# A change to a kernel

A Trainium2 kernel in raw Bass. Each change is traced through the code before it is run; then its result is given, and at the end why.

## The inputs

From the reference program:

~~~python
kernel_name = 'mk_adj_preln_d4_adj_r2_e82a8a'
~~~

The reference program's inputs, by name, type and shape:

~~~text
x: float32 [4096, 128]
adj: float32 [4096, 4096]
L0_gnn_weight: float32 [128, 128]
L0_gnn_bias: float32 [128]
L1_gnn_W: float32 [128, 128]
L1_gnn_b: float32 [128]
L2_gnn_W: float32 [128, 128]
L2_gnn_b: float32 [128]
L3_gnn_W: float32 [128, 256]
L3_gnn_b: float32 [128]
~~~

## The kernel

This version passes the check below. Parts that the changes do not touch are left out, as marked.

~~~python
import concourse.bass as bass
from concourse import mybir
from contextlib import ExitStack
import math
import numpy as np
P = 128
class Chain:
    def __init__(self, engine, semaphore, per_round):
        self.engine, self.semaphore, self.per_round = engine, semaphore, per_round
    def start(self, n):
        self.base, self.k = n * self.per_round, 0
    def step(self, instruction, apart=None):
        self.k += 1
        instruction.then_inc(self.semaphore, 1)
        self.engine.wait_ge(self.semaphore, self.base + self.k)
        if apart is not None:
            apart()
    def end(self):
        assert self.k == self.per_round, (self.k, self.per_round)
def gnn_program(nc, x, adj, adjT, weights, bias_rows, bias0_col, h1_rows, out):
    f32, u32 = mybir.dt.float32, mybir.dt.uint32
    ALU, ACT, AX = mybir.AluOpType, mybir.ActivationFunctionType, mybir.AxisListType
    N, D = x.shape
    NT = N // P
    W = 512
    T = W // P
    NB = N // W
    NSLOT = 4
    KPS = NT // NSLOT
    TOPK = 32
    LN_EPS = 1e-5
    MAXNORM = float(np.float32(1.0 - 0.004))
    ART_MAX = math.atanh(MAXNORM)
    ART_CLIP = float(np.float32(1.0 - 1e-7))
    TINY = 1e-15
    TINY2 = TINY * TINY
    SERIES_BELOW = 0.1
    LOWEST = -3.4028234663852886e38
# ... lines 39 to 42 left out
    with ExitStack() as ctx:
        def sb(name, shape, dt=f32):
            return ctx.enter_context(nc.sbuf_tensor(name, shape, dt))
        def sem(name):
            return ctx.enter_context(nc.semaphore(name))
        ring = sb("ring", [P, NSLOT, KPS, W])
        resid = sb("resid", [P, NT, D])
        xa = sb("xa", [P, NT, D])
# ... lines 51 to 79 left out
        ps = [ctx.enter_context(nc.psum_tensor(f"ps{b}", [P, W], f32)) for b in range(8)]
        BACK, HTP, WOUT, DOT = ps[2], ps[3], ps[4], ps[5]
# ... lines 82 to 84 left out
        slot_free = [sem(f"slot_free{s}") for s in range(NSLOT)]
        chain, bias_norm, bias_std, bias_tanh = sem("chain"), sem("bias_norm"), sem("bias_std"), sem("bias_tanh")
        hbc_ready, vcol_psum, vcol_ready = sem("hbc_ready"), sem("vcol_psum"), sem("vcol_ready")
        LN_KEYS = ("chain", "var", "std", "scale", "applied")
        ln = {k: sem(f"ln_{k}") for k in LN_KEYS}
        ln2 = {k: sem(f"ln2_{k}") for k in LN_KEYS}
        hTp_ready, hT_copied = sem("hTp_ready"), sem("hT_copied")
        wout_ready, wout_taken = sem("wout_ready"), sem("wout_taken")
        hnorm_done, mx_copied, mxnorm_done = sem("hnorm_done"), sem("mx_copied"), sem("mxnorm_done")
        mob = {k: (sem(f"mob_{k}_in"), sem(f"mob_{k}_out")) for k in ("norms", "ln_x", "tanh", "hn", "ln_h")}
        xa_scaled, xa_ready = sem("xa_scaled"), sem("xa_ready")
        acc_taken, back_ready, back_taken = sem("acc_taken"), sem("back_ready"), sem("back_taken")
        relu_ready = sem("relu_ready")
        p1_chain = sem("p1_chain")
        u_norms, u_std, vn_ready, vn_tanh = sem("u_norms"), sem("u_std"), sem("vn_ready"), sem("vn_tanh")
        x1_ready, hl_ready, hl_stored = sem("x1_ready"), sem("hl_ready"), sem("hl_stored")
        nat_in = [sem(f"nat_in{i}") for i in range(2)]
        top_chain, idx_ready = sem("top_chain"), sem("idx_ready")
        gathered = [sem(f"gathered{i}") for i in range(2)]
        gmax_ready, x2_ready = sem("gmax_ready"), sem("x2_ready")
        acc2_copied, y1_psum, y1_ready, xb_ready = sem("acc2_copied"), sem("y1_psum"), sem("y1_ready"), sem("xb_ready")
        silu_ready, x3_ready = sem("silu_ready"), sem("x3_ready")
        self_psum, self_ready, self_added = sem("self_psum"), sem("self_ready"), sem("self_added")
        h3_copied, out_ready, out_stored = sem("h3_copied"), sem("out_ready"), sem("out_stored")
        block = ctx.enter_context(nc.Block())
        def flat(ap):
            return ap.rearrange("p t c -> p (t c)")
        def blk(buf, b):
            return buf[:, b * T:(b + 1) * T, :] if isinstance(b, int) else buf[:, bass.ds(b * T, T), :]
        def tile(buf, t):
            return buf[:, t, :]
        def spread(row, count):
            return row.rearrange("p (o c) -> p o c", o=1).broadcast_to([P, count, D])
        def block_done(eng, product, b):
            eng.wait_ge(slot_free[NSLOT - 1], NB * product + b + 1)
        @block.sync
        def _(sp):
            sp.dma_start(resid[:, :, :], x_v).then_inc(x_in, 16)
            sp.dma_start(wt[:, :, :], weights.rearrange("w k c -> k w c")).then_inc(consts, 16)
            sp.dma_start(flat(bc[:, :, :]), bias_rows.partition_broadcast(P)).then_inc(consts, 16)
            sp.dma_start(b0c[:, :], bias0_col).then_inc(consts, 16)
            def load_blocks(product):
                with sp.Fori(0, NB) as b:
                    for s in range(NSLOT):
                        sp.wait_ge(slot_free[s], NB * product + b)
                        sp.dma_start(ring[:, s, :, :], adjT_slot[s][:, :, bass.ds(b * W, W)])\
                          .then_inc(slot_full[s], 16)
            load_blocks(0)
            with sp.Fori(0, NB) as r:
                for s in range(NSLOT):
                    sp.wait_ge(slot_free[s], NB + r)
                    sp.dma_start(ring[:, s, :, :].rearrange("p k i -> p (k i)"),
                                 adjT[bass.ds((r * NSLOT + s) * P, P), :]).then_inc(slot_full[s], 16)
            load_blocks(2)
            load_blocks(3)
        @block.tensor
        def _(pe):
            pe.wait_ge(id_ready, 1)
            pe.wait_ge(consts, 48)
            pe.wait_ge(hbc_ready, 1)
            nc.tensor.matmul(DOT[:, 8:9], wt[:, 1, :], hbc[:, :], start=True, stop=True).then_inc(vcol_psum, 1)
            pe.wait_ge(vcol_ready, 1)
            def transposes(dst, src, ready):
                for j in range(T):
                    last = nc.tensor.transpose(dst[:, j * P:(j + 1) * P], src(j), ident[:, :])
                last.then_inc(ready, 1)
            def weigh(dst, srcT, w, ready):
                for j in range(T):
                    last = nc.tensor.matmul(dst[:, j * P:(j + 1) * P], srcT[:, j * P:(j + 1) * P], wt[:, w, :],
                                            start=True, stop=True)
                if ready is not None:
                    last.then_inc(ready, 1)
            def h_transposed(n):
                pe.wait_ge(ln["applied"], n + 1)
                pe.wait_ge(hT_copied, n)
                transposes(HTP, lambda j: hblk[:, j, :], hTp_ready)
            with pe.Fori(0, NB) as g:
                h_transposed(g)
                pe.wait_ge(hT_copied, g + 1)
                pe.wait_ge(mx_copied, g)
                weigh(WOUT, hT, 0, None)
                for j in range(T):
                    last = nc.tensor.matmul(DOT[:, j:j + 1], hT[:, j * P:(j + 1) * P], vcol[:, :],
                                            start=True, stop=True)
                last.then_inc(wout_ready, 1)
            def product_block(b, bank, operand, product, operand_ready, steps, bank_waits):
                for s, v in bank_waits:
                    pe.wait_ge(s, v)
                for k in range(NT):
                    if k % KPS == 0:
                        pe.wait_ge(slot_full[k // KPS], 16 * (NB * product + b + 1))
                    if k % T == 0 and operand_ready is not None:
                        pe.wait_ge(operand_ready, k // T + 1)
                    last = nc.tensor.matmul(ps[bank][:, :], operand[:, k, :], ring[:, k // KPS, k % KPS, :],
                                            start=(k == 0), stop=(k == NT - 1))
                    if k % KPS == KPS - 1:
                        last.then_inc(slot_free[k // KPS], 1)
                    if k in steps:
                        steps[k]()
            def product_blocks(n0, product, operand, operand_ready, steps, bank_waits):
                product_block(0, 0, operand, product, operand_ready, {}, bank_waits)
                with pe.Fori(0, NB // 2 - 1) as i:
                    for d in (1, 2):
                        b = 2 * i + d
                        product_block(b, d % 2, operand, product, None, steps(b - 1), [(acc_taken, b + (n0 - 1))])
                product_block(NB - 1, 1, operand, product, None, steps(NB - 2), [(acc_taken, n0 + NB - 2)])
                for step in steps(NB - 1).values():
                    step()
            def u_back(b):
                pe.wait_ge(acc_taken, b + 1)
                pe.wait_ge(back_taken, b)
                transposes(BACK, lambda j: uT[:, 0, j * P:(j + 1) * P], back_ready)
            def h1_product(b):
                pe.wait_ge(hT_copied, NB + b + 1)
                pe.wait_ge(wout_taken, b)
                weigh(WOUT, hT, 2, wout_ready)
            def steps1(b):
                return {6: lambda: u_back(b), 20: lambda: h_transposed(b + NB), 26: lambda: h1_product(b)}
            pe.wait_ge(mx_copied, NB)
            product_blocks(0, 0, xa, xa_ready, steps1, [])
            pe.wait_ge(back_taken, NB)
            pe.wait_ge(hT_copied, 2 * NB)
            pe.wait_ge(wout_taken, NB)
            def product2(r, first, final):
                for s in range(NSLOT):
                    pe.wait_ge(ln2["applied"], r * NSLOT + s + 1)
                    pe.wait_ge(slot_full[s], 16 * (NB + r + 1))
                    for b in range(NB):
                        last = nc.tensor.matmul(ps[b][:, :], hk[:, s % 2, :], ring[:, s, b, :],
                                                start=(first and s == 0), stop=(final and s == NSLOT - 1))
                    last.then_inc(slot_free[s], 1)
            product2(0, True, False)
            with pe.Fori(1, NB - 1) as r:
                product2(r, False, False)
            product2(NB - 1, False, True)
            for b in range(NB):
                pe.wait_ge(acc2_copied, b + 1)
                weigh(ps[b], uT[:, b % 2, :], 3, y1_psum)
            def weigh_neighbours(n, w):
                pe.wait_ge(acc_taken, n + NB + 1)
                pe.wait_ge(wout_taken, n + NB)
                weigh(WOUT, uT[:, 0, :], w, wout_ready)
            def self_product(b):
                pe.wait_ge(hT_copied, 2 * NB + b + 1)
                pe.wait_ge(self_ready, b)
                weigh(BACK, hT, 4, self_psum)
            def steps3(b):
                return {6: lambda: weigh_neighbours(b, 3), 20: lambda: h_transposed(b + 2 * NB),
                        26: lambda: self_product(b)}
            product_blocks(NB, 2, xb, xb_ready, steps3, [(y1_ready, NB)])
            product_blocks(2 * NB, 3, xa, h3_copied, lambda b: {6: lambda: weigh_neighbours(b + NB, 5)},
                           [(acc_taken, 2 * NB - 1)])
        @block.scalar
        def _(act):
            act.wait_ge(bias_norm, 1)
# ... lines 240 to 242 left out
            def ln_std(n, s, width):
                act.wait_ge(s["var"], n + 1)
                nc.scalar.activation(lnv[:, 1, 0:width], lnv[:, 0, 0:width], ACT.Sqrt).then_inc(s["std"], 1)
                act.wait_ge(s["scale"], n + 1)
            def h_block(n, b):
                ln_std(n, ln, T)
                act.wait_ge(hTp_ready, n)
                for j in range(T):
                    last = nc.scalar.activation(hblk[:, j, :], tile(resid, b * T + j), ACT.Relu,
                                                bias=lnv[:, 3, j:j + 1], scale=lnv[:, 2, j:j + 1])
                last.then_inc(ln["applied"], 1)
            def hT_copy(n):
                act.wait_ge(hTp_ready, n + 1)
                nc.scalar.activation(hT[:, :], HTP[:, :], ACT.Copy).then_inc(hT_copied, 1)
            with act.Fori(0, NB) as g:
                act.wait_ge(hnorm_done, g)
                h_block(g, g)
                hT_copy(g)
                act.wait_ge(wout_ready, g + 1)
                nc.scalar.activation(flat(blk(xb, g)), WOUT[:, :], ACT.Copy)
                nc.scalar.activation(pn[:, 2, bass.ds(g * T, T)], DOT[:, 0:T], ACT.Copy).then_inc(mx_copied, 1)
            def function(key, dst, src, func):
                act.wait_ge(mob[key][0], 1)
                nc.scalar.activation(dst, src, func).then_inc(mob[key][1], 1)
# ... lines 267 to 270 left out
            function("ln_h", pv[:, 6:8, :], pv[:, 4:6, :], ACT.Ln)
            def acc_copy(product, b, bank):
                block_done(act, product, b)
                nc.scalar.activation(uT[:, 0, :], ps[bank][:, :], ACT.Copy).then_inc(acc_taken, 1)
            def after1(b, bank):
                act.wait_ge(back_ready, b)
                acc_copy(0, b, bank)
                act.wait_ge(back_ready, b + 1)
                act.wait_ge(x1_ready, b)
                nc.scalar.activation(flat(rblk[:, :, :]), BACK[:, :], ACT.Relu).then_inc(relu_ready, 1)
                for j in range(T):
                    last = nc.scalar.activation(sq_act[:, j, :], BACK[:, j * P:(j + 1) * P], ACT.Square,
                                                accum_out=nb2[:, 0, j:j + 1])
                last.then_inc(back_taken, 1)
                act.wait_ge(u_norms, b + 1)
                nc.scalar.activation(bv[:, 2:4, :], bv[:, 0:2, :], ACT.Sqrt).then_inc(u_std, 1)
                act.wait_ge(vn_ready, b + 1)
                nc.scalar.activation(bv[:, 7, :], bv[:, 6, :], ACT.Tanh).then_inc(vn_tanh, 1)
                h_block(b + NB, b)
                hT_copy(b + NB)
            with act.Fori(0, NB // 2) as i:
                after1(2 * i, 0)
                after1(2 * i + 1, 1)
            def nat_load(t, half):
                act.dma_start(nat[:, half, :], adj[bass.ds(t * P, P), :]).then_inc(nat_in[half], 16)
            def h2_tile(r, s):
                t = r * NSLOT + s
                ln_std(t, ln2, 1)
                if s >= 2:
                    act.wait_ge(slot_free[s - 2], NB + r + 1)
                else:
                    act.wait_ge(slot_free[s + 2], NB + r)
                nc.scalar.activation(hk[:, s % 2, :], tile(resid, t), ACT.Relu, bias=lnv[:, 3, 0:1],
                                     scale=lnv[:, 2, 0:1]).then_inc(ln2["applied"], 1)
            act.dma_start(nat[:, 0, :], adj[0:P, :]).then_inc(nat_in[0], 16)
            act.dma_start(nat[:, 1, :], adj[P:2 * P, :]).then_inc(nat_in[1], 16)
            with act.Fori(0, NB - 1) as r:
                for s in range(NSLOT):
                    act.wait_ge(idx_ready, r * NSLOT + s + 1)
                    nat_load(r * NSLOT + s + 2, s % 2)
                    h2_tile(r, s)
            for s in range(NSLOT):
                if s < 2:
                    act.wait_ge(idx_ready, NT - NSLOT + s + 1)
                    act.dma_start(nat[:, s, :], adj[(NT - 2 + s) * P:(NT - 1 + s) * P, :]).then_inc(nat_in[s], 16)
                h2_tile(NB - 1, s)
            def silu1(b):
                act.wait_ge(y1_ready, b + 1)
                nc.scalar.activation(blk(xb, b), (yblk, rblk)[b % 2][:, :, :], ACT.Silu).then_inc(xb_ready, 1)
            block_done(act, 1, NB - 1)
            for b in range(NB):
# ... lines 322 to 327 left out
            def after3(b, bank):
                act.wait_ge(wout_ready, 2 * NB + b)
                acc_copy(2, b, bank)
                act.wait_ge(wout_taken, b + NB + 1)
                nc.scalar.activation(rblk[:, :, :], yblk[:, :, :], ACT.Silu).then_inc(silu_ready, 1)
                act.wait_ge(h3_copied, b)
                h_block(b + 2 * NB, b)
                hT_copy(b + 2 * NB)
            act.wait_ge(y1_psum, NB)
# ... lines 337 to 344 left out
        def _(dve):
            V = nc.vector
# ... lines 347 to 349 left out
            def row_norm2(acc, a, j=0):
                return V.scalar_tensor_tensor(out=sq_dve[:, j, :], in0=a, scalar=1.0, in1=a,
                                              op0=ALU.mult, op1=ALU.mult, accum_out=acc)
            dve.wait_ge(consts, 48)
            go(row_norm2(bsc[:, 0:1], bc[:, 0, :]))
            V.tensor_scalar(bsc[:, 1:2], bsc[:, 0:1], TINY2, None, ALU.max).then_inc(bias_norm, 1)
            dve.wait_ge(bias_std, 1)
            V.tensor_scalar(bsc[:, 3:4], bsc[:, 2:3], TINY, None, ALU.max).then_inc(bias_std, 1)
            dve.wait_ge(bias_std, 2)
            go(V.reciprocal(bsc[:, 5:6], bsc[:, 3:4]))
            dve.wait_ge(bias_tanh, 1)
            go(V.scalar_tensor_tensor(out=bsc[:, 6:7], in0=bsc[:, 4:5], scalar=MAXNORM, in1=bsc[:, 5:6],
                                      op0=ALU.min, op1=ALU.mult))
            V.tensor_scalar(hbc[:, :], b0c[:, :], bsc[:, 6:7], None, ALU.mult).then_inc(hbc_ready, 1)
            go(V.tensor_scalar(hb[:, :], bc[:, 0, :], bsc[:, 6:7], None, ALU.mult))
            go(row_norm2(bsc[:, 7:8], hb[:, :]))
            dve.wait_ge(vcol_psum, 1)
            V.tensor_copy(vcol[:, :], DOT[:, 8:9]).then_inc(vcol_ready, 1)
            def apart():
                dve.sem_inc(spare_dve, 1)
            ln_chain = {id(s): Chain(dve, s["chain"], 3) for s in (ln, ln2)}
            def ln_stats(n, s, src):
                c, width = ln_chain[id(s)], len(src)
                c.start(n)
                apart()
                for j, a in enumerate(src):
                    last = V.bn_stats(stats[:, j, :], a)
                c.step(last, apart)
                for j in range(width):
                    last = V.bn_aggr(mv[:, j, :], stats[:, j, :])
                c.step(last)
                dve.wait_ge(s["applied"], n)
                V.tensor_scalar(lnv[:, 0, 0:width], mv[:, 0:width, 1], LN_EPS, None, ALU.add).then_inc(s["var"], 1)
                dve.wait_ge(s["std"], n + 1)
                c.step(V.reciprocal(lnv[:, 2, 0:width], lnv[:, 1, 0:width]))
                V.scalar_tensor_tensor(out=lnv[:, 3, 0:width], in0=mv[:, 0:width, 0], scalar=-1.0,
                                       in1=lnv[:, 2, 0:width], op0=ALU.mult, op1=ALU.mult).then_inc(s["scale"], 1)
                c.end()
            def resid_tiles(b):
                return [tile(resid, b * T + j) for j in range(T)]
            def h0_norms(g, before):
                dve.wait_ge(ln["applied"], g + 1)
                dve.wait_ge(mxnorm_done, before)
                for j in range(T):
                    last = row_norm2(pn[:, 0, bass.ds(g * T + j, 1)], hblk[:, j, :], j)
                last.then_inc(hnorm_done, 1)
            def mx_norms(g, before):
                dve.wait_ge(mx_copied, g + 1)
                dve.wait_ge(hnorm_done, before)
                dve.wait_ge(mxnorm_done, g)
                for j in range(T):
                    last = row_norm2(pn[:, 1, bass.ds(g * T + j, 1)], tile(xb, g * T + j), j)
                last.then_inc(mxnorm_done, 1)
            dve.wait_ge(x_in, 16)
            ln_stats(0, ln, resid_tiles(0))
# ... lines 405 to 407 left out
                h0_norms(g, g - 1)
                mx_norms(g - 1, g + 1)
            mx_norms(NB - 1, NB)
            dve.wait_ge(hnorm_done, NB)
            dve.wait_ge(mxnorm_done, NB)
            def col(i):
                return pv[:, i, :]
            def ts(dst, a, s1, op1, s2=None, op2=None):
                go(V.tensor_scalar(dst, a, s1, s2, op1, op2) if op2 is not None else
                   V.tensor_scalar(dst, a, s1, None, op1))
            def stt(dst, a, s, b, op1, op2):
                go(V.scalar_tensor_tensor(out=dst, in0=a, scalar=s, in1=b, op0=op1, op1=op2))
            def tt(dst, a, b, op):
                go(V.tensor_tensor(dst, a, b, op))
# ... lines 422 to 440 left out
            xn, mxn, ratio, s1, q, xy = col(8), col(9), col(10), col(11), pn[:, 1, :], col(14)
            V.tensor_scalar(pv[:, 0:2, :], pn[:, 0:2, :], TINY2, None, ALU.max).then_inc(mob["norms"][0], 1)
            dve.wait_ge(mob["norms"][1], 1)
            ts(pv[:, 8:10, :], pv[:, 2:4, :], TINY, ALU.max)
# ... lines 445 to 467 left out
            stt(col(16), col(17), hb2, col(16), ALU.mult, ALU.add)
            V.tensor_scalar(col(0), col(16), TINY2, None, ALU.max).then_inc(mob["hn"][0], 1)
            dve.wait_ge(mob["hn"][1], 1)
            ts(xn, col(1), TINY, ALU.max)
# ... lines 472 to 474 left out
            with dve.Fori(0, NB) as g:
# ... lines 476 to 480 left out
                for j in range(T):
                    last = V.scalar_tensor_tensor(out=tile(xa, g * T + j), in0=hb[:, :],
                                                  scalar=beta[:, bass.ds(g * T + j, 1)], in1=tile(xb, g * T + j),
                                                  op0=ALU.mult, op1=ALU.add)
                last.then_inc(xa_ready, 1)
            c1 = Chain(dve, p1_chain, 8)
            def after1(b):
                c1.start(b)
                un, rn, inv, delta, vn, th = (bv[:, i, :] for i in (2, 3, 4, 5, 6, 7))
                dve.wait_ge(relu_ready, b + 1)
                for j in range(T):
                    last = row_norm2(nb2[:, 1, j:j + 1], rblk[:, j, :], j)
                c1.step(last)
                dve.wait_ge(back_taken, b + 1)
                V.tensor_scalar(bv[:, 0:2, :], nb2[:, :, :], TINY2, None, ALU.max).then_inc(u_norms, 1)
                dve.wait_ge(u_std, b + 1)
                c1.step(V.tensor_scalar(un, un, TINY, None, ALU.max))
                c1.step(V.reciprocal(inv, un))
                c1.step(V.scalar_tensor_tensor(out=delta, in0=un, scalar=ART_MAX, in1=inv, op0=ALU.min, op1=ALU.mult))
                c1.step(V.tensor_tensor(vn, delta, rn, ALU.mult))
                V.tensor_scalar(vn, vn, TINY, None, ALU.max).then_inc(vn_ready, 1)
                dve.wait_ge(vn_ready, b + 1)
                c1.step(V.reciprocal(inv, vn))
                c1.step(V.tensor_tensor(inv, inv, delta, ALU.mult))
                dve.wait_ge(vn_tanh, b + 1)
                c1.step(V.scalar_tensor_tensor(out=inv, in0=th, scalar=MAXNORM, in1=inv, op0=ALU.min, op1=ALU.mult))
                for j in range(T):
                    last = V.scalar_tensor_tensor(out=tile(resid, b * T + j), in0=rblk[:, j, :], scalar=inv[:, j:j + 1],
                                                  in1=tile(resid, b * T + j), op0=ALU.mult, op1=ALU.add)
                last.then_inc(x1_ready, 1)
                dve.wait_ge(x1_ready, b + 1)
                ln_stats(b + NB, ln, resid_tiles(b))
                dve.wait_ge(wout_ready, b + NB + 1)
                dve.wait_ge(hl_stored, 16 * b)
                V.tensor_tensor(yblk[:, :, :], WOUT[:, :].rearrange("p (t c) -> p t c", c=D), spread(bc[:, 1, :], T),
                                ALU.add).then_inc(wout_taken, 1)
                c1.end()
            with dve.Fori(0, NB) as b:
                after1(b)
            ct = Chain(dve, top_chain, TOPK // 8 * 2 + (TOPK // 8 - 1))
            def search(i, half):
                t = 2 * i + half
                ct.start(t)
                dve.wait_ge(nat_in[half], 16 * (i + 1))
                if not isinstance(i, int) or i:
                    dve.wait_ge(gathered[half], 16 * TOPK * i)
                row = nat[:, half, :]
                apart()
                for r in range(TOPK // 8):
                    eight = slice(8 * r, 8 * r + 8)
                    ct.step(V.max(topv[:, eight], row), apart)
                    ct.step(V.max_index(topi[:, half, eight], topv[:, eight], row), apart)
                    if r < TOPK // 8 - 1:
                        ct.step(V.match_replace(row, topv[:, eight], row, LOWEST), apart)
                dve.sem_inc(idx_ready, 1)
                ct.end()
            def use_gathered(i, half):
                t = 2 * i + half
                dve.wait_ge(gathered[half], 16 * TOPK * (i + 1))
                V.tensor_reduce(gmax[:, :], gath[:, half, :].rearrange("p (s c) -> p c s", c=D), axis=AX.X,
                                op=ALU.max).then_inc(gmax_ready, 1)
                dve.wait_ge(gmax_ready, t + 1)
                V.tensor_tensor(tile(resid, t), tile(resid, t), gmax[:, :], ALU.add).then_inc(x2_ready, 1)
                dve.wait_ge(x2_ready, t + 1)
                ln_stats(t, ln2, [tile(resid, t)])
            search(0, 0)
            with dve.Fori(0, NT // 2 - 1) as i:
                search(i, 1)
                use_gathered(i, 0)
# ... lines 550 to 554 left out
            for b in range(NB):
                dve.wait_ge(y1_psum, b + 1)
                if b >= 2:
                    dve.wait_ge(xb_ready, b - 1)
                V.tensor_tensor((yblk, rblk)[b % 2][:, :, :], ps[b][:, :].rearrange("p (t c) -> p t c", c=D),
                                spread(bc[:, 2, :], T), ALU.add).then_inc(y1_ready, 1)
            def after3(b):
                dve.wait_ge(wout_ready, b + 2 * NB + 1)
                dve.wait_ge(self_added, b)
                V.tensor_tensor(yblk[:, :, :], WOUT[:, :].rearrange("p (t c) -> p t c", c=D), spread(bc[:, 2, :], T),
                                ALU.add).then_inc(wout_taken, 1)
                dve.wait_ge(silu_ready, b + 1)
                V.tensor_tensor(blk(resid, b), blk(resid, b), rblk[:, :, :], ALU.add).then_inc(x3_ready, 1)
                dve.wait_ge(x3_ready, b + 1)
                ln_stats(b + 2 * NB, ln, resid_tiles(b))
                dve.wait_ge(self_psum, b + 1)
                V.tensor_tensor(yblk[:, :, :], BACK[:, :].rearrange("p (t c) -> p t c", c=D), spread(bc[:, 3, :], T),
                                ALU.add).then_inc(self_ready, 1)
                dve.wait_ge(self_ready, b + 1)
                V.tensor_tensor(blk(resid, b), blk(resid, b), yblk[:, :, :], ALU.add).then_inc(self_added, 1)
            dve.wait_ge(xb_ready, NB)
            with dve.Fori(0, NB) as b:
                after3(b)
            dve.wait_ge(self_added, NB)
            with dve.Fori(0, NB) as b:
                dve.wait_ge(wout_ready, b + 3 * NB + 1)
                V.tensor_tensor(blk(xb, b), WOUT[:, :].rearrange("p (t c) -> p t c", c=D), blk(resid, b),
                                ALU.add).then_inc(wout_taken, 1)
        @block.gpsimd
        def _(pool):
            nc.gpsimd.memset(ident[:, :], 0.0).then_inc(id_zero, 1)
            pool.wait_ge(id_zero, 1)
            nc.gpsimd.affine_select(out=ident[:, :], in_=ident[:, :], compare_op=ALU.not_equal, fill=1.0, base=0,
                                    pattern=[[-1, P]], channel_multiplier=1).then_inc(id_ready, 1)
            with pool.Fori(0, NB) as b:
                pool.wait_ge(wout_taken, b + 1)
                pool.dma_start(h1_v[:, bass.ds(b * T, T), :], yblk[:, :, :]).then_inc(hl_stored, 16)
            pool.wait_ge(hl_stored, 16 * NB)
            with pool.Fori(0, NT // 2) as i:
                for half in range(2):
                    pool.wait_ge(idx_ready, 2 * i + half + 1)
                    pool.wait_ge(x2_ready, 2 * i)
                    pool.sem_inc(spare_pool, 1)
                    for k in range(TOPK):
                        pool.indirect_dma_start(gath[:, half, k * D:(k + 1) * D], None, h1_rows,
                                                bass.IndirectOffsetOnAxis(ap=topi[:, half, k:k + 1], axis=0))\
                            .then_inc(gathered[half], 16)
            with pool.Fori(0, NB) as b:
                pool.wait_ge(ln["applied"], b + 2 * NB + 1)
                nc.gpsimd.tensor_copy(blk(xa, b), hblk[:, :, :]).then_inc(h3_copied, 1)
            with pool.Fori(0, NB) as b:
                pool.wait_ge(wout_taken, b + 2 * NB + 1)
                pool.dma_start(out_v[:, bass.ds(b * T, T), :], blk(xb, b)).then_inc(out_stored, 16)
            pool.wait_ge(out_stored, 16 * NB)
def kernel(x, adj, L0_gnn_weight, L0_gnn_bias, L1_gnn_W, L1_gnn_b, L2_gnn_W, L2_gnn_b, L3_gnn_W, L3_gnn_b):
    import concourse.bacc as _bacc
    from concourse.bass_utils import run_bass_kernel_spmd as _run
    x, adj, w0, w1, w2, w3 = (np.asarray(a) for a in (x, adj, L0_gnn_weight, L1_gnn_W, L2_gnn_W, L3_gnn_W))
    D = x.shape[1]
    arrays = {
        "x": np.ascontiguousarray(x),
        "adj": np.ascontiguousarray(adj),
        "adjT": np.ascontiguousarray(adj.T),
        "weights": np.stack([w0.T, w0, w1.T, w2, w3[:, :D].T, w3[:, D:].T]),
        "bias_rows": np.concatenate([np.asarray(b) for b in (L0_gnn_bias, L1_gnn_b, L2_gnn_b, L3_gnn_b)]),
        "bias0_col": np.ascontiguousarray(np.asarray(L0_gnn_bias).reshape(D, 1)),
    }
    nc = _bacc.Bacc("TRN2", target_bir_lowering=False, num_devices=1)
    args = [nc.dram_tensor(n, a.shape, mybir.dt.from_np(a.dtype), kind="ExternalInput").ap() for n, a in arrays.items()]
    h1_rows = nc.dram_tensor("h1_rows", x.shape, mybir.dt.float32, kind="Internal").ap()
    out = nc.dram_tensor("out", x.shape, mybir.dt.float32, kind="ExternalOutput").ap()
    gnn_program(nc, *args, h1_rows, out)
    return _run(nc, [arrays], core_ids=[0]).results[0]["out"]
~~~

## The check

Each version is built for the chip and then run in the instruction-level simulator with its race detector on. The run must end, and the outputs must be finite and agree with the reference within bounds. A version can fail by a data race, a semaphore race, a deadlock, NaN or inf, wrong values, a read of memory that it has not written, or a refusal by the build. The simulator fills memory that was never written with NaN and refuses most reads of bytes that still belong to an earlier tile.

## Change 1, to the kernel above

~~~diff
--- before.py
+++ after.py
@@ -97,7 +97,7 @@
         relu_ready = sem("relu_ready")
         p1_chain = sem("p1_chain")
         u_norms, u_std, vn_ready, vn_tanh = sem("u_norms"), sem("u_std"), sem("vn_ready"), sem("vn_tanh")
-        x1_ready, hl_ready, hl_stored = sem("x1_ready"), sem("hl_ready"), sem("hl_stored")
+        x1_ready, hl_copied, hl_stored = sem("x1_ready"), sem("hl_copied"), sem("hl_stored")
         nat_in = [sem(f"nat_in{i}") for i in range(2)]
         top_chain, idx_ready = sem("top_chain"), sem("idx_ready")
         gathered = [sem(f"gathered{i}") for i in range(2)]
@@ -106,6 +106,9 @@
         silu_ready, x3_ready = sem("silu_ready"), sem("x3_ready")
         self_psum, self_ready, self_added = sem("self_psum"), sem("self_ready"), sem("self_added")
         h3_copied, out_ready, out_stored = sem("h3_copied"), sem("out_ready"), sem("out_stored")
+        credited = [*slot_free, hT_copied, mx_copied, acc_taken, back_taken, wout_taken, self_ready, hTp_ready,
+                    hnorm_done, mxnorm_done, back_ready, x1_ready, h3_copied, ln["applied"], ln2["applied"],
+                    hl_copied, x2_ready, self_added, idx_ready, xa_ready, xb_ready]
         block = ctx.enter_context(nc.Block())
         def flat(ap):
             return ap.rearrange("p t c -> p (t c)")
@@ -116,7 +119,7 @@
         def spread(row, count):
             return row.rearrange("p (o c) -> p o c", o=1).broadcast_to([P, count, D])
         def block_done(eng, product, b):
-            eng.wait_ge(slot_free[NSLOT - 1], NB * product + b + 1)
+            eng.wait_ge(slot_free[NSLOT - 1], 1 + NB * product + b + 1)
         @block.sync
         def _(sp):
             sp.dma_start(resid[:, :, :], x_v).then_inc(x_in, 16)
@@ -126,13 +129,13 @@
             def load_blocks(product):
                 with sp.Fori(0, NB) as b:
                     for s in range(NSLOT):
-                        sp.wait_ge(slot_free[s], NB * product + b)
+                        sp.wait_ge(slot_free[s], 1 + NB * product + b)
                         sp.dma_start(ring[:, s, :, :], adjT_slot[s][:, :, bass.ds(b * W, W)])\
                           .then_inc(slot_full[s], 16)
             load_blocks(0)
             with sp.Fori(0, NB) as r:
                 for s in range(NSLOT):
-                    sp.wait_ge(slot_free[s], NB + r)
+                    sp.wait_ge(slot_free[s], 1 + NB + r)
                     sp.dma_start(ring[:, s, :, :].rearrange("p k i -> p (k i)"),
                                  adjT[bass.ds((r * NSLOT + s) * P, P), :]).then_inc(slot_full[s], 16)
             load_blocks(2)
@@ -155,13 +158,13 @@
                 if ready is not None:
                     last.then_inc(ready, 1)
             def h_transposed(n):
-                pe.wait_ge(ln["applied"], n + 1)
-                pe.wait_ge(hT_copied, n)
+                pe.wait_ge(ln["applied"], 1 + n + 1)
+                pe.wait_ge(hT_copied, 1 + n)
                 transposes(HTP, lambda j: hblk[:, j, :], hTp_ready)
             with pe.Fori(0, NB) as g:
                 h_transposed(g)
-                pe.wait_ge(hT_copied, g + 1)
-                pe.wait_ge(mx_copied, g)
+                pe.wait_ge(hT_copied, 1 + g + 1)
+                pe.wait_ge(mx_copied, 1 + g)
                 weigh(WOUT, hT, 0, None)
                 for j in range(T):
                     last = nc.tensor.matmul(DOT[:, j:j + 1], hT[:, j * P:(j + 1) * P], vcol[:, :],
@@ -174,7 +177,7 @@
                     if k % KPS == 0:
                         pe.wait_ge(slot_full[k // KPS], 16 * (NB * product + b + 1))
                     if k % T == 0 and operand_ready is not None:
-                        pe.wait_ge(operand_ready, k // T + 1)
+                        pe.wait_ge(operand_ready, 1 + k // T + 1)
                     last = nc.tensor.matmul(ps[bank][:, :], operand[:, k, :], ring[:, k // KPS, k % KPS, :],
                                             start=(k == 0), stop=(k == NT - 1))
                     if k % KPS == KPS - 1:
@@ -186,28 +189,28 @@
                 with pe.Fori(0, NB // 2 - 1) as i:
                     for d in (1, 2):
                         b = 2 * i + d
-                        product_block(b, d % 2, operand, product, None, steps(b - 1), [(acc_taken, b + (n0 - 1))])
-                product_block(NB - 1, 1, operand, product, None, steps(NB - 2), [(acc_taken, n0 + NB - 2)])
+                        product_block(b, d % 2, operand, product, None, steps(b - 1), [(acc_taken, b + n0)])
+                product_block(NB - 1, 1, operand, product, None, steps(NB - 2), [(acc_taken, n0 + NB - 1)])
                 for step in steps(NB - 1).values():
                     step()
             def u_back(b):
-                pe.wait_ge(acc_taken, b + 1)
-                pe.wait_ge(back_taken, b)
+                pe.wait_ge(acc_taken, 1 + b + 1)
+                pe.wait_ge(back_taken, 1 + b)
                 transposes(BACK, lambda j: uT[:, 0, j * P:(j + 1) * P], back_ready)
             def h1_product(b):
-                pe.wait_ge(hT_copied, NB + b + 1)
-                pe.wait_ge(wout_taken, b)
+                pe.wait_ge(hT_copied, 1 + NB + b + 1)
+                pe.wait_ge(wout_taken, 1 + b)
                 weigh(WOUT, hT, 2, wout_ready)
             def steps1(b):
                 return {6: lambda: u_back(b), 20: lambda: h_transposed(b + NB), 26: lambda: h1_product(b)}
-            pe.wait_ge(mx_copied, NB)
+            pe.wait_ge(mx_copied, 1 + NB)
             product_blocks(0, 0, xa, xa_ready, steps1, [])
-            pe.wait_ge(back_taken, NB)
-            pe.wait_ge(hT_copied, 2 * NB)
-            pe.wait_ge(wout_taken, NB)
+            pe.wait_ge(back_taken, 1 + NB)
+            pe.wait_ge(hT_copied, 1 + 2 * NB)
+            pe.wait_ge(wout_taken, 1 + NB)
             def product2(r, first, final):
                 for s in range(NSLOT):
-                    pe.wait_ge(ln2["applied"], r * NSLOT + s + 1)
+                    pe.wait_ge(ln2["applied"], 1 + r * NSLOT + s + 1)
                     pe.wait_ge(slot_full[s], 16 * (NB + r + 1))
                     for b in range(NB):
                         last = nc.tensor.matmul(ps[b][:, :], hk[:, s % 2, :], ring[:, s, b, :],
@@ -221,19 +224,19 @@
                 pe.wait_ge(acc2_copied, b + 1)
                 weigh(ps[b], uT[:, b % 2, :], 3, y1_psum)
             def weigh_neighbours(n, w):
-                pe.wait_ge(acc_taken, n + NB + 1)
-                pe.wait_ge(wout_taken, n + NB)
+                pe.wait_ge(acc_taken, 1 + n + NB + 1)
+                pe.wait_ge(wout_taken, 1 + n + NB)
                 weigh(WOUT, uT[:, 0, :], w, wout_ready)
             def self_product(b):
-                pe.wait_ge(hT_copied, 2 * NB + b + 1)
-                pe.wait_ge(self_ready, b)
+                pe.wait_ge(hT_copied, 1 + 2 * NB + b + 1)
+                pe.wait_ge(self_ready, 1 + b)
                 weigh(BACK, hT, 4, self_psum)
             def steps3(b):
                 return {6: lambda: weigh_neighbours(b, 3), 20: lambda: h_transposed(b + 2 * NB),
                         26: lambda: self_product(b)}
             product_blocks(NB, 2, xb, xb_ready, steps3, [(y1_ready, NB)])
             product_blocks(2 * NB, 3, xa, h3_copied, lambda b: {6: lambda: weigh_neighbours(b + NB, 5)},
-                           [(acc_taken, 2 * NB - 1)])
+                           [(acc_taken, 2 * NB)])
         @block.scalar
         def _(act):
             act.wait_ge(bias_norm, 1)
@@ -246,16 +249,16 @@
                 act.wait_ge(s["scale"], n + 1)
             def h_block(n, b):
                 ln_std(n, ln, T)
-                act.wait_ge(hTp_ready, n)
+                act.wait_ge(hTp_ready, 1 + n)
                 for j in range(T):
                     last = nc.scalar.activation(hblk[:, j, :], tile(resid, b * T + j), ACT.Relu,
                                                 bias=lnv[:, 3, j:j + 1], scale=lnv[:, 2, j:j + 1])
                 last.then_inc(ln["applied"], 1)
             def hT_copy(n):
-                act.wait_ge(hTp_ready, n + 1)
+                act.wait_ge(hTp_ready, 1 + n + 1)
                 nc.scalar.activation(hT[:, :], HTP[:, :], ACT.Copy).then_inc(hT_copied, 1)
             with act.Fori(0, NB) as g:
-                act.wait_ge(hnorm_done, g)
+                act.wait_ge(hnorm_done, 1 + g)
                 h_block(g, g)
                 hT_copy(g)
                 act.wait_ge(wout_ready, g + 1)
@@ -273,10 +276,10 @@
                 block_done(act, product, b)
                 nc.scalar.activation(uT[:, 0, :], ps[bank][:, :], ACT.Copy).then_inc(acc_taken, 1)
             def after1(b, bank):
-                act.wait_ge(back_ready, b)
+                act.wait_ge(back_ready, 1 + b)
                 acc_copy(0, b, bank)
-                act.wait_ge(back_ready, b + 1)
-                act.wait_ge(x1_ready, b)
+                act.wait_ge(back_ready, 1 + b + 1)
+                act.wait_ge(x1_ready, 1 + b)
                 nc.scalar.activation(flat(rblk[:, :, :]), BACK[:, :], ACT.Relu).then_inc(relu_ready, 1)
                 for j in range(T):
                     last = nc.scalar.activation(sq_act[:, j, :], BACK[:, j * P:(j + 1) * P], ACT.Square,
@@ -297,21 +300,21 @@
                 t = r * NSLOT + s
                 ln_std(t, ln2, 1)
                 if s >= 2:
-                    act.wait_ge(slot_free[s - 2], NB + r + 1)
+                    act.wait_ge(slot_free[s - 2], 1 + NB + r + 1)
                 else:
-                    act.wait_ge(slot_free[s + 2], NB + r)
+                    act.wait_ge(slot_free[s + 2], 1 + NB + r)
                 nc.scalar.activation(hk[:, s % 2, :], tile(resid, t), ACT.Relu, bias=lnv[:, 3, 0:1],
                                      scale=lnv[:, 2, 0:1]).then_inc(ln2["applied"], 1)
             act.dma_start(nat[:, 0, :], adj[0:P, :]).then_inc(nat_in[0], 16)
             act.dma_start(nat[:, 1, :], adj[P:2 * P, :]).then_inc(nat_in[1], 16)
             with act.Fori(0, NB - 1) as r:
                 for s in range(NSLOT):
-                    act.wait_ge(idx_ready, r * NSLOT + s + 1)
+                    act.wait_ge(idx_ready, 1 + r * NSLOT + s + 1)
                     nat_load(r * NSLOT + s + 2, s % 2)
                     h2_tile(r, s)
             for s in range(NSLOT):
                 if s < 2:
-                    act.wait_ge(idx_ready, NT - NSLOT + s + 1)
+                    act.wait_ge(idx_ready, 1 + NT - NSLOT + s + 1)
                     act.dma_start(nat[:, s, :], adj[(NT - 2 + s) * P:(NT - 1 + s) * P, :]).then_inc(nat_in[s], 16)
                 h2_tile(NB - 1, s)
             def silu1(b):
@@ -328,9 +331,9 @@
             def after3(b, bank):
                 act.wait_ge(wout_ready, 2 * NB + b)
                 acc_copy(2, b, bank)
-                act.wait_ge(wout_taken, b + NB + 1)
+                act.wait_ge(wout_taken, 1 + b + NB + 1)
                 nc.scalar.activation(rblk[:, :, :], yblk[:, :, :], ACT.Silu).then_inc(silu_ready, 1)
-                act.wait_ge(h3_copied, b)
+                act.wait_ge(h3_copied, 1 + b)
                 h_block(b + 2 * NB, b)
                 hT_copy(b + 2 * NB)
             act.wait_ge(y1_psum, NB)
@@ -378,7 +381,7 @@
                 for j in range(width):
                     last = V.bn_aggr(mv[:, j, :], stats[:, j, :])
                 c.step(last)
-                dve.wait_ge(s["applied"], n)
+                dve.wait_ge(s["applied"], 1 + n)
                 V.tensor_scalar(lnv[:, 0, 0:width], mv[:, 0:width, 1], LN_EPS, None, ALU.add).then_inc(s["var"], 1)
                 dve.wait_ge(s["std"], n + 1)
                 c.step(V.reciprocal(lnv[:, 2, 0:width], lnv[:, 1, 0:width]))
@@ -388,15 +391,15 @@
             def resid_tiles(b):
                 return [tile(resid, b * T + j) for j in range(T)]
             def h0_norms(g, before):
-                dve.wait_ge(ln["applied"], g + 1)
-                dve.wait_ge(mxnorm_done, before)
+                dve.wait_ge(ln["applied"], 1 + g + 1)
+                dve.wait_ge(mxnorm_done, 1 + before)
                 for j in range(T):
                     last = row_norm2(pn[:, 0, bass.ds(g * T + j, 1)], hblk[:, j, :], j)
                 last.then_inc(hnorm_done, 1)
             def mx_norms(g, before):
-                dve.wait_ge(mx_copied, g + 1)
-                dve.wait_ge(hnorm_done, before)
-                dve.wait_ge(mxnorm_done, g)
+                dve.wait_ge(mx_copied, 1 + g + 1)
+                dve.wait_ge(hnorm_done, 1 + before)
+                dve.wait_ge(mxnorm_done, 1 + g)
                 for j in range(T):
                     last = row_norm2(pn[:, 1, bass.ds(g * T + j, 1)], tile(xb, g * T + j), j)
                 last.then_inc(mxnorm_done, 1)
@@ -408,8 +411,8 @@
                 h0_norms(g, g - 1)
                 mx_norms(g - 1, g + 1)
             mx_norms(NB - 1, NB)
-            dve.wait_ge(hnorm_done, NB)
-            dve.wait_ge(mxnorm_done, NB)
+            dve.wait_ge(hnorm_done, 1 + NB)
+            dve.wait_ge(mxnorm_done, 1 + NB)
             def col(i):
                 return pv[:, i, :]
             def ts(dst, a, s1, op1, s2=None, op2=None):
@@ -491,7 +494,7 @@
                 for j in range(T):
                     last = row_norm2(nb2[:, 1, j:j + 1], rblk[:, j, :], j)
                 c1.step(last)
-                dve.wait_ge(back_taken, b + 1)
+                dve.wait_ge(back_taken, 1 + b + 1)
                 V.tensor_scalar(bv[:, 0:2, :], nb2[:, :, :], TINY2, None, ALU.max).then_inc(u_norms, 1)
                 dve.wait_ge(u_std, b + 1)
                 c1.step(V.tensor_scalar(un, un, TINY, None, ALU.max))
@@ -508,10 +511,10 @@
                     last = V.scalar_tensor_tensor(out=tile(resid, b * T + j), in0=rblk[:, j, :], scalar=inv[:, j:j + 1],
                                                   in1=tile(resid, b * T + j), op0=ALU.mult, op1=ALU.add)
                 last.then_inc(x1_ready, 1)
-                dve.wait_ge(x1_ready, b + 1)
+                dve.wait_ge(x1_ready, 1 + b + 1)
                 ln_stats(b + NB, ln, resid_tiles(b))
                 dve.wait_ge(wout_ready, b + NB + 1)
-                dve.wait_ge(hl_stored, 16 * b)
+                dve.wait_ge(hl_copied, 1 + b)
                 V.tensor_tensor(yblk[:, :, :], WOUT[:, :].rearrange("p (t c) -> p t c", c=D), spread(bc[:, 1, :], T),
                                 ALU.add).then_inc(wout_taken, 1)
                 c1.end()
@@ -522,8 +525,6 @@
                 t = 2 * i + half
                 ct.start(t)
                 dve.wait_ge(nat_in[half], 16 * (i + 1))
-                if not isinstance(i, int) or i:
-                    dve.wait_ge(gathered[half], 16 * TOPK * i)
                 row = nat[:, half, :]
                 apart()
                 for r in range(TOPK // 8):
@@ -541,7 +542,7 @@
                                 op=ALU.max).then_inc(gmax_ready, 1)
                 dve.wait_ge(gmax_ready, t + 1)
                 V.tensor_tensor(tile(resid, t), tile(resid, t), gmax[:, :], ALU.add).then_inc(x2_ready, 1)
-                dve.wait_ge(x2_ready, t + 1)
+                dve.wait_ge(x2_ready, 1 + t + 1)
                 ln_stats(t, ln2, [tile(resid, t)])
             search(0, 0)
             with dve.Fori(0, NT // 2 - 1) as i:
@@ -555,12 +556,12 @@
             for b in range(NB):
                 dve.wait_ge(y1_psum, b + 1)
                 if b >= 2:
-                    dve.wait_ge(xb_ready, b - 1)
+                    dve.wait_ge(xb_ready, 1 + b - 1)
                 V.tensor_tensor((yblk, rblk)[b % 2][:, :, :], ps[b][:, :].rearrange("p (t c) -> p t c", c=D),
                                 spread(bc[:, 2, :], T), ALU.add).then_inc(y1_ready, 1)
             def after3(b):
                 dve.wait_ge(wout_ready, b + 2 * NB + 1)
-                dve.wait_ge(self_added, b)
+                dve.wait_ge(self_added, 1 + b)
                 V.tensor_tensor(yblk[:, :, :], WOUT[:, :].rearrange("p (t c) -> p t c", c=D), spread(bc[:, 2, :], T),
                                 ALU.add).then_inc(wout_taken, 1)
                 dve.wait_ge(silu_ready, b + 1)
@@ -570,40 +571,44 @@
                 dve.wait_ge(self_psum, b + 1)
                 V.tensor_tensor(yblk[:, :, :], BACK[:, :].rearrange("p (t c) -> p t c", c=D), spread(bc[:, 3, :], T),
                                 ALU.add).then_inc(self_ready, 1)
-                dve.wait_ge(self_ready, b + 1)
+                dve.wait_ge(self_ready, 1 + b + 1)
                 V.tensor_tensor(blk(resid, b), blk(resid, b), yblk[:, :, :], ALU.add).then_inc(self_added, 1)
-            dve.wait_ge(xb_ready, NB)
+            dve.wait_ge(xb_ready, 1 + NB)
             with dve.Fori(0, NB) as b:
                 after3(b)
-            dve.wait_ge(self_added, NB)
+            dve.wait_ge(self_added, 1 + NB)
             with dve.Fori(0, NB) as b:
                 dve.wait_ge(wout_ready, b + 3 * NB + 1)
                 V.tensor_tensor(blk(xb, b), WOUT[:, :].rearrange("p (t c) -> p t c", c=D), blk(resid, b),
                                 ALU.add).then_inc(wout_taken, 1)
         @block.gpsimd
         def _(pool):
+            for s in credited:
+                pool.sem_inc(s, 1)
             nc.gpsimd.memset(ident[:, :], 0.0).then_inc(id_zero, 1)
             pool.wait_ge(id_zero, 1)
             nc.gpsimd.affine_select(out=ident[:, :], in_=ident[:, :], compare_op=ALU.not_equal, fill=1.0, base=0,
                                     pattern=[[-1, P]], channel_multiplier=1).then_inc(id_ready, 1)
             with pool.Fori(0, NB) as b:
-                pool.wait_ge(wout_taken, b + 1)
+                pool.wait_ge(wout_taken, 1 + b + 1)
                 pool.dma_start(h1_v[:, bass.ds(b * T, T), :], yblk[:, :, :]).then_inc(hl_stored, 16)
+                pool.wait_ge(hl_stored, 16 * (b + 1))
+                pool.sem_inc(hl_copied, 1)
             pool.wait_ge(hl_stored, 16 * NB)
             with pool.Fori(0, NT // 2) as i:
                 for half in range(2):
-                    pool.wait_ge(idx_ready, 2 * i + half + 1)
-                    pool.wait_ge(x2_ready, 2 * i)
+                    pool.wait_ge(idx_ready, 1 + 2 * i + half + 1)
+                    pool.wait_ge(x2_ready, 1 + 2 * i)
                     pool.sem_inc(spare_pool, 1)
                     for k in range(TOPK):
                         pool.indirect_dma_start(gath[:, half, k * D:(k + 1) * D], None, h1_rows,
                                                 bass.IndirectOffsetOnAxis(ap=topi[:, half, k:k + 1], axis=0))\
                             .then_inc(gathered[half], 16)
             with pool.Fori(0, NB) as b:
-                pool.wait_ge(ln["applied"], b + 2 * NB + 1)
+                pool.wait_ge(ln["applied"], 1 + b + 2 * NB + 1)
                 nc.gpsimd.tensor_copy(blk(xa, b), hblk[:, :, :]).then_inc(h3_copied, 1)
             with pool.Fori(0, NB) as b:
-                pool.wait_ge(wout_taken, b + 2 * NB + 1)
+                pool.wait_ge(wout_taken, 1 + b + 2 * NB + 1)
                 pool.dma_start(out_v[:, bass.ds(b * T, T), :], blk(xb, b)).then_inc(out_stored, 16)
             pool.wait_ge(out_stored, 16 * NB)
 def kernel(x, adj, L0_gnn_weight, L0_gnn_bias, L1_gnn_W, L1_gnn_b, L2_gnn_W, L2_gnn_b, L3_gnn_W, L3_gnn_b):
~~~

### Trace

1. The diff in order.
   - `hl_ready` becomes `hl_copied`.
   - A list `credited` names 25 semaphores (with four `slot_free`).
   - `block_done`, the SP loads, and the PE, ACT, DVE and Pool waits on those semaphores rise by 1. The `acc_taken` targets become `b + n0`, `n0 + NB - 1` and `2 * NB`.
   - DVE's `hl_stored, 16 * b` becomes `hl_copied, 1 + b`.
   - `search` loses its `gathered` wait.
   - Pool first increments every credited semaphore, and after each h1 store it waits on `hl_stored` and increments `hl_copied`.
   - Buffers touched by these orders include ring, hT, hblk, uT, yblk, topi, DRAM `h1_rows`, PSUM BACK, HTP, WOUT and DOT.

2. Is every wait on a credited semaphore raised, by exactly 1? One left low would be released one event early; one raised without a credit could hang.
   - `slot_free`: `block_done`, both SP loops and both branches of `h2_tile`, all raised.
   - `hT_copied`: `h_transposed`, the g loop, `h1_product`, `2 * NB` and `self_product`.
   - `mx_copied`: g, NB, and DVE g+1.
   - `back_taken`: `u_back`, NB, DVE.
   - `wout_taken`: three PE waits, ACT `after3`, two Pool loops.
   - `hTp_ready`, `back_ready`, `x1_ready`, `h3_copied`, `self_ready`, `self_added`, `idx_ready` and `x2_ready`: all printed uses raised.
   - `ln["applied"]` and `ln2["applied"]`: PE `h_transposed` and `product2`, DVE `ln_stats` and `h0_norms`, Pool.
   - `hnorm_done` and `mxnorm_done`: ACT, `h0_norms`, `mx_norms`, and the final pair.
   - `wout_ready`, `relu_ready` and `y1_ready` are neither credited nor raised. The printed lines balance.

3. The `acc_taken` rewrites by number. Product 0 has n0 = 0: b = 1 waited for 0 and now waits for 1 (the credit alone); b = 2 waited for 1 and now for 2. The last trip goes from NB-2 to NB-1. For product 2, n0 = NB and b = 1 goes from NB to NB+1. Product 3's first bank goes from 2NB-1 to 2NB. Each is old plus 1.

4. `operand_ready` receives `xa_ready`, `xb_ready` or `h3_copied`. The shared line is now `1 + k // T + 1`, so all three need a credit, and all three are in the list. At k = 0 the target is 2: credit plus one block. `xb_ready` in the y1 loop at b = 2 wants `1 + b - 1` = 2, where it wanted 1. Balanced.

5. Can a raised wait be met by real increments with the credit missing, leaving two ways to meet it? Pool's credits come before its memset, and `id_ready` is raised after the memset and the wait on `id_zero`. PE starts with `pe.wait_ge(id_ready, 1)`, so everything PE does, and everything that follows from it, is after all credits. What runs without PE?
   - DVE `ln_stats(0, ...)` waits `ln["applied"] >= 1`; ACT's first increment there needs `var`, which DVE writes after this wait. Only the credit meets it.
   - ACT `hnorm_done >= 1` at g = 0: DVE's first `hnorm_done` increment waits for `ln["applied"] >= 2`, which needs ACT past this line. Only the credit.
   - ACT `hTp_ready >= 1` in `h_block(0, 0)`: PE's transposes need `applied >= 2`. Only the credit.
   - SP `slot_free[s] >= 1` at b = 0: PE's release needs `slot_full`, which SP's load feeds. Only the credit.

6. The same question for later semaphores. `back_ready >= 1` in ACT `after1(0)`: PE's `u_back(0)` needs `acc_taken >= 2`, raised after this wait. `x1_ready >= 1`: DVE's increment needs `relu_ready`, raised after it. `xa_ready` has DVE as its other incrementer, able to run several blocks ahead, but its blocks follow `mx_norms`, hence PE's matmuls, hence `id_ready`. `ln2["applied"]`, `x2_ready`, `self_added`, `idx_ready` and `xb_ready` rise only far later on the same chain. `hl_copied` and `h3_copied` are raised by Pool itself in program order. At every wait beyond the start the credit is already counted.

7. Can the credits block or be illegal? They are plain `sem_inc`s on Pool with no wait in front, the form already used by `pool.sem_inc(spare_pool, 1)`. Two engines raising one semaphore also occurs in `bias_std`. The number of semaphores does not change: `hl_ready` has no printed use and is replaced. Expressions such as `1 + b + 1` have the shape of the existing `NB + r`.

8. yblk and `hl_copied`. Store b reads yblk; DVE at b+1 overwrites it after `hl_copied >= 2 + b`. For b = 0, target 1 is the credit. For b = 1, target 2 needs Pool's first increment, which follows `pool.wait_ge(hl_stored, 16)`; the Trainium skill's DMA page says that only the full count of 16 means all data has landed, and one store is in flight. Last trip: NB at DVE, NB-1 stores landed. Is a sequencer-only increment here a false completion signal? The PSUM page's warning concerns engine instructions still in flight; this event is a DMA whose semaphore has been waited for. Cycle? Store b needs only `wout_taken >= b + 2`, raised by DVE at b. The following `hl_stored >= 16 * NB` stays.

9. The removed `gathered` wait guarded topi's half and the count. Does another line still cover it? In the loop `search(i, 1)` is followed by `use_gathered(i, 0)`, which waits `gathered[0] >= 16 * TOPK * (i + 1)`. Any later `search(i+1, 0)` on DVE comes after it and formerly asked for that value. For i = 0: 512, then topi half 0 is rewritten. For half 1, `search(i+1, 1)` formerly asked for `gathered[1]` at 512·(i+1); `use_gathered(i, 1)` asks for the same. That call lies in lines 550 to 554, left out; since `gathered[1]` must be consumed for tile 2i+1 and `ln_stats(t, ln2, ...)` counts tiles in order, tile 2i+1 must be used before `use_gathered(i+1, 0)`, but its place against `search(i+1, 1)` follows only if it is in the same loop body, as the loop bound NT//2 - 1 with a lead of one search implies. The removed wait had then nothing left to order.

10. Do the gathers overrun the count? Pool's next 32 gathers on a half need `idx_ready` for that half's next search, and that search still follows the `use_gathered` wait, so 512·(i+1) cannot be met by later gathers. gath itself is guarded by `x2_ready >= 1 + 2i`: 2i real tiles, as earlier.

11. Weighing. The riskiest changes are the removed `gathered` wait, closed by `dve.wait_ge(gathered[half], 16 * TOPK * (i + 1))` in `use_gathered` earlier on DVE's stream, and the credits, closed by `id_ready` and by the first waits that only the credit can meet. The remaining risk is in the left-out lines. The forecast is a pass.

Verdict before the run: it passes the check (chance of passing: 88 in 100).

### Result

The version passed the check.

## Why change 1 passed

A near version failed with a data race:

~~~text
RaceCondition: Single-core race (core 0)
READ(xa) without proper synchronization with prior op WRITE(xa) which is Pool instruction #1047, but this READ is only synchronized with Pool instructions through #1046.
Prior Instruction I-2919 :  PL TensorCopy out=[dt.float32@xa_set:R[Pool_tmp_2926][[4096, 128], [1, 512]]] in=[dt.float32@hblk_set:[[512, 128], [1, 512]]]  update:S[h3_copied]++1
Current Instruction I-973 :  PE Matmult wait:S[h3_copied]>=8 out=[dt.float32@ps0_set:[[512, 128], [1, 512]]] in=[dt.float32@ring_set+14336:[[16384, 128], [1, 512]], dt.float32@xa_set+3584:[[4096, 128], [1, 128]]] start_tensor_calc=False stop_tensor_calc=False tile_size=(128, 128) tile_position=(0, 0) 
~~~

From that version to this one:

~~~diff
--- before.py
+++ after.py
@@ -109,5 +109,5 @@
         credited = [*slot_free, hT_copied, mx_copied, acc_taken, back_taken, wout_taken, self_ready, hTp_ready,
                     hnorm_done, mxnorm_done, back_ready, x1_ready, h3_copied, ln["applied"], ln2["applied"],
-                    hl_copied, x2_ready, self_added, idx_ready]
+                    hl_copied, x2_ready, self_added, idx_ready, xa_ready, xb_ready]
         block = ctx.enter_context(nc.Block())
         def flat(ap):
@@ -178,5 +178,5 @@
                         pe.wait_ge(slot_full[k // KPS], 16 * (NB * product + b + 1))
                     if k % T == 0 and operand_ready is not None:
-                        pe.wait_ge(operand_ready, k // T + 1)
+                        pe.wait_ge(operand_ready, 1 + k // T + 1)
                     last = nc.tensor.matmul(ps[bank][:, :], operand[:, k, :], ring[:, k // KPS, k % KPS, :],
                                             start=(k == 0), stop=(k == NT - 1))
@@ -557,5 +557,5 @@
                 dve.wait_ge(y1_psum, b + 1)
                 if b >= 2:
-                    dve.wait_ge(xb_ready, b - 1)
+                    dve.wait_ge(xb_ready, 1 + b - 1)
                 V.tensor_tensor((yblk, rblk)[b % 2][:, :, :], ps[b][:, :].rearrange("p (t c) -> p t c", c=D),
                                 spread(bc[:, 2, :], T), ALU.add).then_inc(y1_ready, 1)
@@ -574,5 +574,5 @@
                 dve.wait_ge(self_ready, 1 + b + 1)
                 V.tensor_tensor(blk(resid, b), blk(resid, b), yblk[:, :, :], ALU.add).then_inc(self_added, 1)
-            dve.wait_ge(xb_ready, NB)
+            dve.wait_ge(xb_ready, 1 + NB)
             with dve.Fori(0, NB) as b:
                 after3(b)
~~~

The easiest place to break it is PE's shared line in `product_block`, where one expression serves three semaphores: `xa_ready`, `xb_ready` and `h3_copied`. Pool's `for s in credited: pool.sem_inc(s, 1)` adds one count that stands for no data, so each credited semaphore needs one more in every wait. A shared wait is right only if all three are credited, or none.

The passing version lists all three and waits `1 + k // T + 1`; DVE's own `xb_ready` waits rise likewise.

The near version credited `h3_copied` alone of the three and kept `k // T + 1`. In its message `xa_set+3584` is 28 · 128, so k = 28 and block 7, with T = 4. The wait `h3_copied>=8` was then met by the credit and seven copies, while block 7 comes from the eighth. That is the message's "WRITE(xa) which is Pool instruction #1047", with PE synchronised only "through #1046". Here the target is 9: credit plus eight copies. Before the credits existed, 8 was right, for 8 meant eight copies.

The deciding rule, from the code, is that a credit of one requires one more in each wait; the message shows it missing. A passing simulator run says nothing of the chip (not run).

The trace in hindsight. The forecast was right. Step 4 decided it: all three operand semaphores need a credit and all three have it, which is exactly where the near version raced.

Step 1 is false: "names 25 semaphores (with four `slot_free`)". The list has 24: four `slot_free` and 20 others.

Step 5 is wrong to list DVE's `ln_stats(0, ...)` and ACT's `hTp_ready` wait in `h_block(0, 0)` under what runs without PE. Both follow DVE's `dve.wait_ge(vcol_psum, 1)`, which PE's first matmul raises after `id_ready`. Its finding that only the credit meets those waits still holds.

Step 7's claim that two engines raise `bias_std` rests on left-out ACT lines; only DVE's increment is printed. Step 9 rests on left-out lines for the later `search` calls and `use_gathered(i, 1)`, as its own inference from the loop bound shows. The pass settles for the simulator that the removed `gathered` wait was covered there, and that the credits meet no semaphore race or hang.

To carry over. When a semaphore gets an initial credit, raise every wait on it by that amount, and where one wait line takes its semaphore as a parameter and one target expression serves them all, check that every semaphore passed to it has the same credit.
